# Reworked reciprocal-square-root chain on VectorE, with the side work interleaved between its steps rescheduled

A Trainium2 kernel in raw Bass, reviewed for correctness before it was run.

## The reference

~~~python
import numpy as np
import jax
import jax.numpy as jnp
def _softmax(x, axis=-1):
    return jax.nn.softmax(x, axis=axis)
def _gelu(x):
    return jax.nn.gelu(x, approximate=True)
def _silu(x):
    return jax.nn.silu(x)
def _sigmoid(x):
    return jax.nn.sigmoid(x)
def _layernorm(x, axis=-1, eps=1e-05):
    m = jnp.mean(x, axis=axis, keepdims=True)
    v = jnp.var(x, axis=axis, keepdims=True)
    return (x - m) / jnp.sqrt(v + eps)
def _scatter_add(tgt, idx, src, axis=0):
    return tgt.at[idx].add(src)
def _segment_sum(src, seg, n):
    return jax.ops.segment_sum(src, seg, n)
kernel_name = 'mk_gnn_preln_d1_gnn_r32_b36566'
def setup_inputs(seed: int=0):
    np.random.seed(seed)
    _w = jnp.asarray
    def _rec_inputs():
        import jax
        import jax.numpy as jnp
        _gk = jax.random.key(seed)
        x = -0.000202 + 1 * jax.random.normal(jax.random.fold_in(_gk, 1), (50000, 128), jnp.float32)
        src = jax.random.randint(jax.random.fold_in(_gk, 2), (25000,), 0, 50000, jnp.int32)
        dst = jax.random.randint(jax.random.fold_in(_gk, 3), (25000,), 0, 50000, jnp.int32)
        _o = jnp.argsort(dst, stable=True)
        src = src[_o]
        dst = dst[_o]
        edge_attr_32 = 0.000279952 + 1.00013 * jax.random.normal(jax.random.fold_in(_gk, 11), (25000, 32), jnp.float32)
        node_vec = jax.random.uniform(jax.random.fold_in(_gk, 13), (50000,), jnp.float32, 0.0, 0.999884)
        return (x, src, dst, edge_attr_32, node_vec)
    x, src, dst, edge_attr_32, node_vec = _rec_inputs()
    def _L0_gnn_setup():
        import jax, jax.numpy as jnp
        import numpy as np
        N_NODES = 50000
        N_EDGES = 20000
        HIDDEN = 128
        EDGE_DIM = 32
        def _init_linear(key, fan_in, fan_out):
            kw, kb = jax.random.split(key)
            bound = 1.0 / np.sqrt(fan_in)
            W = jax.random.uniform(kw, (fan_in, fan_out), jnp.float32, -bound, bound)
            b = jax.random.uniform(kb, (fan_out,), jnp.float32, -bound, bound)
            return (W, b)
        def _layernorm(x, gamma, beta, eps=1e-05):
            mu = jnp.mean(x, axis=-1, keepdims=True)
            var = jnp.mean(jnp.square(x - mu), axis=-1, keepdims=True)
            return (x - mu) * jax.lax.rsqrt(var + eps) * gamma + beta
        key = jax.random.key(seed)
        ks = jax.random.split(key, 10)
        node_features = jax.random.normal(ks[0], (N_NODES, HIDDEN), jnp.float32)
        edge_index = jax.random.randint(ks[1], (2, N_EDGES), 0, N_NODES, jnp.int64)
        edge_features = jax.random.normal(ks[2], (N_EDGES, EDGE_DIM), jnp.float32)
        coordination = jax.random.uniform(ks[3], (N_NODES,), jnp.float32)
        msg_in = 2 * HIDDEN + EDGE_DIM + 2
        upd_in = 2 * HIDDEN + 1
        mW1, mb1 = _init_linear(ks[4], msg_in, HIDDEN)
        mW2, mb2 = _init_linear(ks[5], HIDDEN, HIDDEN)
        uW1, ub1 = _init_linear(ks[6], upd_in, HIDDEN)
        uW2, ub2 = _init_linear(ks[7], HIDDEN, HIDDEN)
        ln_gamma = jnp.ones((HIDDEN,), jnp.float32)
        ln_beta = jnp.zeros((HIDDEN,), jnp.float32)
        return {'node_features': node_features, 'edge_index': edge_index, 'edge_features': edge_features, 'coordination': coordination, 'mW1': mW1, 'mb1': mb1, 'mW2': mW2, 'mb2': mb2, 'uW1': uW1, 'ub1': ub1, 'uW2': uW2, 'ub2': ub2, 'ln_gamma': ln_gamma, 'ln_beta': ln_beta}
    _L0_gnn_all = _L0_gnn_setup()
    _L0_gnn_in = {k: v for k, v in _L0_gnn_all.items() if k in ('mW1', 'mb1', 'mW2', 'mb2', 'uW1', 'ub1', 'uW2', 'ub2', 'ln_gamma', 'ln_beta')}
    del _L0_gnn_all
    return {'x': x, 'src': src, 'dst': dst, 'edge_attr_32': edge_attr_32, 'node_vec': node_vec, 'L0_gnn_mW1': _L0_gnn_in['mW1'], 'L0_gnn_mb1': _L0_gnn_in['mb1'], 'L0_gnn_mW2': _L0_gnn_in['mW2'], 'L0_gnn_mb2': _L0_gnn_in['mb2'], 'L0_gnn_uW1': _L0_gnn_in['uW1'], 'L0_gnn_ub1': _L0_gnn_in['ub1'], 'L0_gnn_uW2': _L0_gnn_in['uW2'], 'L0_gnn_ub2': _L0_gnn_in['ub2'], 'L0_gnn_ln_gamma': _L0_gnn_in['ln_gamma'], 'L0_gnn_ln_beta': _L0_gnn_in['ln_beta']}
def reference(x, src, dst, edge_attr_32, node_vec, L0_gnn_mW1, L0_gnn_mb1, L0_gnn_mW2, L0_gnn_mb2, L0_gnn_uW1, L0_gnn_ub1, L0_gnn_uW2, L0_gnn_ub2, L0_gnn_ln_gamma, L0_gnn_ln_beta):
    import jax
    import jax.numpy as jnp
    def _L0_gnn_ref(node_features, edge_index, edge_features, coordination, mW1, mb1, mW2, mb2, uW1, ub1, uW2, ub2, ln_gamma, ln_beta):
        import jax, jax.numpy as jnp
        import numpy as np
        N_NODES = 50000
        N_EDGES = 20000
        HIDDEN = 128
        EDGE_DIM = 32
        def _init_linear(key, fan_in, fan_out):
            kw, kb = jax.random.split(key)
            bound = 1.0 / np.sqrt(fan_in)
            W = jax.random.uniform(kw, (fan_in, fan_out), jnp.float32, -bound, bound)
            b = jax.random.uniform(kb, (fan_out,), jnp.float32, -bound, bound)
            return (W, b)
        def _layernorm(x, gamma, beta, eps=1e-05):
            mu = jnp.mean(x, axis=-1, keepdims=True)
            var = jnp.mean(jnp.square(x - mu), axis=-1, keepdims=True)
            return (x - mu) * jax.lax.rsqrt(var + eps) * gamma + beta
        n_nodes = node_features.shape[0]
        src, dst = (edge_index[0], edge_index[1])
        edge_input = jnp.concatenate([node_features[src], node_features[dst], edge_features, coordination[src][:, None], coordination[dst][:, None]], axis=-1)
        h = jax.nn.silu(edge_input @ mW1 + mb1)
        messages = h @ mW2 + mb2
        aggregated = jax.ops.segment_sum(messages, dst, num_segments=n_nodes)
        update_input = jnp.concatenate([node_features, aggregated, coordination[:, None]], axis=-1)
        u = jax.nn.silu(update_input @ uW1 + ub1)
        upd = u @ uW2 + ub2
        return _layernorm(node_features + upd, ln_gamma, ln_beta)
    edge_index = jnp.stack([src, dst])
    h = jnp.maximum(_layernorm(x, axis=-1), 0.0)
    x = x + _L0_gnn_ref(h, edge_index, edge_attr_32, node_vec, L0_gnn_mW1, L0_gnn_mb1, L0_gnn_mW2, L0_gnn_mb2, L0_gnn_uW1, L0_gnn_ub1, L0_gnn_uW2, L0_gnn_ub2, L0_gnn_ln_gamma, L0_gnn_ln_beta)
    return x
_drawn_inputs = setup_inputs
def setup_inputs(seed=0):
    import zlib
    import numpy as np
    out = dict(_drawn_inputs(seed))
    spreads = {'L0_gnn_ln_gamma': (1.0, 0.2), 'L0_gnn_ln_beta': (0.0, 0.1)}
    factors = {'edge_attr_32': 8.0,
     'node_vec': 8.0,
     'L0_gnn_mW1': 5.093,
     'L0_gnn_mb1': 34.836,
     'L0_gnn_mW2': 4.941,
     'L0_gnn_mb2': 51.506,
     'L0_gnn_ub1': 6.929}
    for name, (base, spread) in spreads.items():
        noise = np.random.default_rng([zlib.crc32(name.encode()), seed]).standard_normal(out[name].shape)
        drawn = base * np.exp(spread * noise) if base else spread * noise
        out[name] = jnp.asarray(drawn.astype(out[name].dtype))
    for name, factor in factors.items():
        out[name] = (out[name] * factor).astype(out[name].dtype)
    return out
~~~

## The kernel before

This version passed the check below.

Parts that the change does not touch are left out, as marked.

~~~python
from contextlib import ExitStack
import concourse.bass as bass
from concourse import mybir
P = 128
H = 128
EDGE_DIM = 32
NODES = 50000
EDGES = 25000
EPS = 1e-5
E_TILES = 4
E_STEP = E_TILES * P
EDGE_STEPS = -(-EDGES // E_STEP)
EDGES_PAD = EDGE_STEPS * E_STEP
N_TILES = 8
N_STEP = N_TILES * P
NODE_STEPS = -(-NODES // N_STEP)
NODES_PAD = NODE_STEPS * N_STEP
DUMMY = NODES_PAD
TABLE_ROWS = NODES_PAD + P
ROW = 1 + H
FEAT = 1 + EDGE_DIM + 1
SRC_ROW = 1 + EDGE_DIM + ROW
RING = 4
NEAR = 1024
SCATTER_LAG = 5
NODE_LAG = 6
ZERO_ROWS = 2048
ZERO_DMAS = NODES_PAD // ZERO_ROWS
CLEAR_ITS = 6
ZERO_REACH = 6
X_ON_VECTOR = 3
X_EARLY = 2
N_PARTS = 9 * N_TILES
PART_GROUPS = 1 + -(-NODE_STEPS // N_TILES)
ZERO_FIRST = 5
assert ZERO_REACH * N_STEP + NEAR <= ZERO_FIRST * ZERO_ROWS
MAGIC = 0x5F3759DF
NEWTON = 3
C_IDENT, C_LOWER, C_DUMMY, C_PLACE = 0, P, 2 * P, 2 * P + 1
EDGE_COLS = EDGES_PAD // P
C_COLS = C_PLACE + EDGE_COLS
WHOLE, EDGES_ONLY, NODES_ONLY = "whole", "edges", "nodes"
def wait(eng, semaphore, count):
    if isinstance(count, int) and count <= 0:
        return
    eng.wait_ge(semaphore, count)
def wait_apart(eng, semaphore, count, passed):
    if isinstance(count, int) and count <= 0:
        return
    eng.wait_ge(semaphore, count)
    eng.sem_inc(passed, 1)
class Step:
    def __init__(self, n, phase, quarter):
        self.n = n
        self.slot = phase % RING
        self.fills4 = quarter + phase // RING
        self.half = phase % 2
        self.fills2 = 2 * quarter + phase // 2
class Iteration:
    def __init__(self, mode, phase, quarter):
# ... lines 61 to 63 left out
        self.edges, self.nodes = mode != NODES_ONLY, mode != EDGES_ONLY
        self.lag = NODE_LAG if mode == WHOLE else 2
    def _step(self, shift, steps, present):
        n = self.n + shift
        if not present or (isinstance(n, int) and not 0 <= n < steps):
            return None
        return Step(n, self.phase + shift, self.quarter)
    def edge(self, shift):
        return self._step(shift, EDGE_STEPS, self.edges)
    def node(self, shift):
        return self._step(shift - self.lag, NODE_STEPS, self.nodes)
    def edges_upto(self, shift):
        if not self.edges:
            return EDGE_STEPS
        n = self.n + shift + 1
        return min(max(n, 0), EDGE_STEPS) if isinstance(n, int) else n
    def nodes_upto(self, shift):
        if not self.nodes:
            return 0
        n = self.n - self.lag + shift + 1
        return min(max(n, 0), NODE_STEPS) if isinstance(n, int) else n
    def stats_before(self):
        return self.n + (EDGE_STEPS if self.mode == NODES_ONLY else 0)
PIPELINES = {WHOLE: (NODE_LAG + 4, EDGE_STEPS - 2, NODE_STEPS + NODE_LAG + 3),
             EDGES_ONLY: (SCATTER_LAG + 4, EDGE_STEPS - 2, EDGE_STEPS + SCATTER_LAG),
# ... lines 89 to 100 left out
def gnn_layer(nc, rows, ends, dst_place, attr, node_vec, mW1, mb1, mW2, mb2, uW1, ub1, uW2, ub2,
              gamma, beta, consts, out):
    f32, bf16, i32 = mybir.dt.float32, mybir.dt.bfloat16, mybir.dt.int32
    ALU, ACT, AX = mybir.AluOpType, mybir.ActivationFunctionType, mybir.AxisListType
    ends_v = ends.rearrange("(s p t) c -> s p (t c)", p=P, t=E_TILES)
# ... lines 106 to 109 left out
    table = nc.dram_tensor("table", (TABLE_ROWS, H), f32, kind="Internal").ap()
    table_v = table[0:NODES_PAD, :].rearrange("(s p j) f -> s p (j f)", p=P, j=N_TILES)
    ctx = ExitStack()
    with ctx:
        def sb(name, shape, dt=f32):
            return ctx.enter_context(nc.sbuf_tensor(name, shape, dt))
        def pb(name, shape, dt=f32):
            return ctx.enter_context(nc.psum_tensor(name, shape, dt))
        def sem(name):
            return ctx.enter_context(nc.semaphore(name))
# ... lines 120 to 140 left out
        zeros = sb("zeros", [P, ZERO_ROWS])
        dst_all = sb("dst_all", [P, EDGE_COLS], i32)
        off_place, off_square = sb("off_place", [P, EDGE_COLS]), sb("off_square", [P, EDGE_COLS])
        off_most, off_max, near = sb("off_most", [P, 1]), sb("off_max", [1, 1]), sb("near", [1, 1], i32)
        end_idx = [sb(f"end_idx{b}", [P, E_TILES, 2], i32) for b in range(RING)]
        dst_row = [sb(f"dst_row{b}", [P, E_STEP], i32) for b in range(RING)]
        src_in = [sb(f"src_in{b}", [P, E_TILES, SRC_ROW]) for b in range(RING)]
        dst_in = [sb(f"dst_in{b}", [P, E_TILES, ROW]) for b in range(RING)]
        ends_norm = [sb(f"ends_norm{b}", [P, 2 * E_TILES, H]) for b in range(2)]
        ends_t, feat_t = sb("ends_t", [P, 2 * E_STEP]), sb("feat_t", [FEAT, E_STEP])
        hidden_e, msg, sums = sb("hidden_e", [P, E_STEP]), sb("msg", [P, E_STEP]), [sb(f"sums{b}", [P, E_TILES, H]) for b in range(RING)]
        equal = [sb(f"equal{b}", [P, E_TILES, P]) for b in range(RING)]
        upto, own_off = sb("upto", [P, E_TILES]), sb("own_off", [P, E_TILES])
        row_off = sb("row_off", [P, E_TILES])
        table_row = [sb(f"table_row{b}", [P, E_TILES], i32) for b in range(RING)]
        x_in = [sb(f"x_in{b}", [P, N_TILES, ROW]) for b in range(RING)]
        agg_in = [sb(f"agg_in{b}", [P, N_TILES, H]) for b in range(2)]
        x_norm = [sb(f"x_norm{b}", [P, N_TILES, H]) for b in range(2)]
        x_beta = [sb(f"x_beta{b}", [P, N_TILES, H]) for b in range(2)]
        h_t = [sb(f"h_t{b}", [P, N_STEP]) for b in range(2)]
        hidden_n = sb("hidden_n", [P, N_STEP])
        y_norm = [sb(f"y_norm{b}", [P, N_TILES, H]) for b in range(2)]
        scaled = sb("scaled", [P, N_TILES, H])
        y_out = [sb(f"y_out{b}", [P, N_TILES, H]) for b in range(2)]
        NS = 3 * N_TILES
        stats = sb("stats", [P, NS, 6])
        s_add, s_sub, s_m2, s_m2s, s_sq, var = (
            sb(n, [P, NS]) for n in ("s_add", "s_sub", "s_m2", "s_m2s", "s_sq", "var"))
        guess = sb("guess", [P, NS], i32)
        root = [sb(f"root{n}", [P, NS]) for n in range(NEWTON)]
        root_a, root_b = sb("root_a", [P, NS]), sb("root_b", [P, NS])
        mean = [sb(f"mean{b}", [P, NS]) for b in range(RING)]
        rstd = [sb(f"rstd{b}", [P, NS]) for b in range(RING)]
        minus = [sb(f"minus{b}", [P, NS]) for b in range(RING)]
        ps_t = pb("ps_t", [P, N_STEP])
        ps_hid = pb("ps_hid", [P, N_STEP])
        ps_upd = pb("ps_upd", [P, N_STEP])
        ps_e = pb("ps_e", [P, E_STEP])
        ps_f = pb("ps_f", [P, E_STEP])
        sp_passed, pool_passed = sem("sp_passed"), sem("pool_passed")
        consts_loaded, weights_loaded = sem("consts_loaded"), sem("weights_loaded")
        zeros_made, zero_first, zero_rest = sem("zeros_made"), sem("zero_first"), sem("zero_rest")
        near_known = sem("near_known")
        off_most_ready, off_row_ready = sem("off_most_ready"), sem("off_row_ready")
        weights_multiplied, weights_copied = sem("weights_multiplied"), sem("weights_copied")
        setup_ops, setup_ready, bias_spread = sem("setup_ops"), sem("setup_ready"), sem("bias_spread")
        parts_ready, parts_transposed, parts_copied = sem("parts_ready"), sem("parts_transposed"), sem("parts_copied")
        edge_loaded = [sem(f"edge_loaded{b}") for b in range(RING)]
        gathered = [sem(f"gathered{b}") for b in range(RING)]
        x_loaded = [sem(f"x_loaded{b}") for b in range(RING)]
        agg_loaded = [sem(f"agg_loaded{b}") for b in range(2)]
        stored = [sem(f"stored{b}") for b in range(2)]
        feat_joined, ends_norm_ready = sem("feat_joined"), sem("ends_norm_ready")
        ends_transposed, ends_copied = sem("ends_transposed"), sem("ends_copied")
        hidden_e_summed, hidden_e_ready = sem("hidden_e_summed"), sem("hidden_e_ready")
# ... lines 196 to 198 left out
        scattered = sem("scattered")
        x_beta_ready, x_norm_ready, x_norm_rest_ready = sem("x_beta_ready"), sem("x_norm_ready"), sem("x_norm_rest_ready")
        x_transposed, x_copied = sem("x_transposed"), sem("x_copied")
        hidden_n_summed, hidden_n_ready = sem("hidden_n_summed"), sem("hidden_n_ready")
        update_summed, y_norm_ready = sem("update_summed"), sem("y_norm_ready")
        scaled_ready, out_ready = sem("scaled_ready"), sem("out_ready")
        stat_ops, rstd_ready = sem("stat_ops"), sem("rstd_ready")
        block = ctx.enter_context(nc.Block())
        def near_flag(eng):
            eng.wait_ge(near_known, 1)
            return eng.value_load(near[0:1, 0:1], min_val=0, max_val=1)
        N_WEIGHTS = 16
        @block.sync
        def _(sp):
            sp.dma_start(dst_all[:, :], dst_place.rearrange("(p j) -> p j", p=P)).then_inc(consts_loaded, 16)
            sp.dma_start(const[:, :], consts).then_inc(consts_loaded, 16)
            loads = (
# ... lines 216 to 226 left out
                (coord[:, :, :], node_vec.rearrange("(s p j) -> p s j", p=P, j=N_TILES)))
            assert len(loads) == N_WEIGHTS
            for dst, source in loads:
                sp.dma_start(dst, source).then_inc(weights_loaded, 16)
# ... lines 231 to 238 left out
            def load_nodes(k):
                b = k.slot
                wait_apart(sp, x_norm_ready, k.n - RING + 1, sp_passed)
                wait_apart(sp, x_norm_rest_ready, k.n - RING + 1, sp_passed)
                wait_apart(sp, x_beta_ready, k.n - RING + 1, sp_passed)
                sp.dma_start(x_in[b][:, :, :].rearrange("p j f -> p (j f)"), rows_v[k.n]).then_inc(x_loaded[b], 16)
            def body(it):
                if isinstance(it.n, int) and it.n == 0:
                    for s in (it.edge(0), it.edge(1)):
                        if s:
# ... lines 249 to 252 left out
                if k := it.node(0):
                    b = k.half
                    reach = k.n + 2 if it.mode == WHOLE else EDGE_STEPS
                    wait_apart(sp, scattered, 16 * E_TILES * (min(reach, EDGE_STEPS) if isinstance(reach, int) else reach), sp_passed)
                    wait_apart(sp, hidden_n_summed, k.n - 1, sp_passed)
                    sp.dma_start(agg_in[b][:, :, :].rearrange("p j f -> p (j f)"), table_v[k.n]).then_inc(agg_loaded[b], 16)
                if k := it.node(-3):
                    b = k.half
                    wait_apart(sp, out_ready, k.n + 1, sp_passed)
                    sp.dma_start(out_v[k.n], y_out[b][:, :, :].rearrange("p j f -> p (j f)")).then_inc(stored[b], 16)
# ... lines 263 to 275 left out
        def _(pool):
            nc.gpsimd.memset(zeros[:, :], 0.0).then_inc(zeros_made, 1)
            def gather(s, t, side, dst):
                nc.gpsimd.indirect_dma_start(
                    out=dst, out_offset=None, in_=rows,
                    in_offset=bass.IndirectOffsetOnAxis(ap=end_idx[s.slot][:, t, side:side + 1], axis=0),
                ).then_inc(gathered[s.slot], 16)
            def body(it):
                new, old = it.edge(0), it.edge(-SCATTER_LAG)
                if new:
                    wait_apart(pool, edge_loaded[new.slot], (new.fills4 + 1) * 48, pool_passed)
                    wait_apart(pool, ends_norm_ready, new.n - RING + 1, pool_passed)
                    wait_apart(pool, ends_transposed, new.n - RING + 1, pool_passed)
                for t in range(E_TILES):
# ... lines 290 to 312 left out
        def _(pe):
# ... lines 314 to 337 left out
            def body(it):
                nxt, k, own, e, old = it.node(1), it.node(0), it.edge(-1), it.edge(-2), it.edge(-3)
                if k:
                    pe.wait_ge(x_copied, k.n + 1)
                    wait(pe, hidden_n_ready, k.n)
                    pe.wait_ge(agg_loaded[k.half], 16 * (k.fills2 + 1))
                    for j in range(N_TILES):
                        if j % E_TILES == 0:
# ... lines 346 to 351 left out
                if old:
                    pe.wait_ge(msg_ready, old.n + 1)
                    pe.wait_ge(equal_ready, old.n + 1)
                    wait(pe, ends_copied, it.edges_upto(-2))
                    for t in range(E_TILES):
                        last = nc.tensor.matmul(ps_f[:, cols(t)], equal[old.slot][:, t, :], msg[:, cols(t)], start=True, stop=True)
                    last.then_inc(sums_summed, 1)
                if e:
                    pe.wait_ge(ends_copied, e.n + 1)
                    wait(pe, msg_ready, e.n)
                    nc.tensor.matmul(ps_e[:, :], w_src[:, :], ends_t[:, 0:E_STEP], start=True, stop=False)
                    nc.tensor.matmul(ps_e[:, :], w_dst[:, :], ends_t[:, E_STEP:], start=False, stop=False)
                    nc.tensor.matmul(ps_e[:, :], w_feat[:, :], feat_t[:, :], start=False, stop=True).then_inc(hidden_e_summed, 1)
                if nxt:
                    pe.wait_ge(x_norm_ready, nxt.n + 1)
                    pe.wait_ge(x_norm_rest_ready, nxt.n + 1)
                    wait(pe, x_copied, nxt.n)
                    wait(pe, ends_copied, it.edges_upto(-2))
                    for j in range(N_TILES):
                        last = nc.tensor.transpose(ps_t[:, cols(j)], x_norm[nxt.half][:, j, :], ident)
                    last.then_inc(x_transposed, 1)
                if k:
                    pe.wait_ge(hidden_n_ready, k.n + 1)
                    for j in range(N_TILES):
                        if j % E_TILES == 0:
                            wait(pe, y_norm_ready, 2 * k.n - 1 + j // E_TILES)
                        nc.tensor.matmul(ps_upd[:, cols(j)], ones_rows[:, :], bias_rows[:, 1, :], start=True, stop=False)
                        nc.tensor.matmul(ps_upd[:, cols(j)], hidden_n[:, cols(j)], w_out[:, :], start=False, stop=False)
# ... lines 380 to 382 left out
                if e:
# ... lines 384 to 387 left out
                    last.then_inc(msg_summed, 1)
                if own:
                    pe.wait_ge(ends_norm_ready, own.n + 1)
                    wait(pe, ends_copied, own.n)
                    wait(pe, x_copied, it.nodes_upto(1))
                    for t in range(2 * E_TILES):
                        nc.tensor.transpose(ps_t[:, cols(t)], ends_norm[own.half][:, t, :], ident)
                    pe.wait_ge(edge_loaded[own.slot], (own.fills4 + 1) * 48)
                    pe.wait_ge(gathered[own.slot], (own.fills4 + 1) * 32 * E_TILES)
                    pe.wait_ge(feat_joined, own.n + 1)
                    wait(pe, sums_ready, it.edges_upto(-3))
                    for t in range(E_TILES):
                        last = nc.tensor.transpose(ps_f[:, cols(t)], src_in[own.slot][:, t, 0:P], ident)
                    last.then_inc(ends_transposed, 1)
            flag = near_flag(pe)
# ... lines 403 to 408 left out
        def _(act):
# ... lines 410 to 414 left out
            for g in range(PART_GROUPS):
                act.wait_ge(parts_transposed, g + 1)
                bank = (ps_t[0:N_PARTS, 0:E_STEP] if g % 2 == 0 else ps_t[0:N_PARTS, E_STEP:N_STEP]).bitcast(bf16)
                if g == 0:
                    dst, n = wc_rows[:, :, :], N_TILES
                else:
                    n = min(N_TILES, NODE_STEPS - (g - 1) * N_TILES)
                    dst = coord_t[:, (g - 1) * N_TILES:(g - 1) * N_TILES + n, :]
# ... lines 423 to 430 left out
            def body(it):
                if it.edges and isinstance(it.n, int) and it.n < CLEAR_ITS:
                    if it.n == 0:
                        act.wait_ge(zeros_made, 1)
                        tail = ZERO_DMAS * ZERO_ROWS
                        clear(tail, (TABLE_ROWS - tail) // P, zero_first)
                    for z in range(it.n * ZERO_DMAS // CLEAR_ITS, (it.n + 1) * ZERO_DMAS // CLEAR_ITS):
                        clear(z * ZERO_ROWS, ZERO_ROWS // P, zero_first if z < ZERO_FIRST else zero_rest)
                nxt, near_nxt, k, prev = it.node(2), it.node(1), it.node(0), it.node(-1)
                own, e, old = it.edge(-1), it.edge(-2), it.edge(-3)
                now, was = it.phase, (it.phase - 1) % RING
                def norm(dst, source, c, slot):
                    return nc.scalar.activation(dst, source, ACT.Identity, bias=minus[slot][:, c:c + 1], scale=rstd[slot][:, c:c + 1])
                if own:
                    act.wait_ge(rstd_ready, it.stats_before())
                    act.wait_ge(gathered[own.slot], (own.fills4 + 1) * 32 * E_TILES)
                    wait(act, ends_transposed, own.n - 1)
                    for t in range(E_TILES):
                        norm(ends_norm[own.half][:, E_TILES + t, :], dst_in[own.slot][:, t, 1:], E_TILES + t, was)
                if old:
                    act.wait_ge(msg_summed, old.n + 1)
                    wait(act, sums_summed, old.n)
                    nc.scalar.activation(msg[:, :], ps_e[:, :], ACT.Copy).then_inc(msg_ready, 1)
                if e:
                    act.wait_ge(ends_transposed, e.n + 1)
                    wait(act, hidden_e_summed, e.n)
                    nc.scalar.activation(ends_t[:, :], ps_t[:, :], ACT.Relu)
                    nc.scalar.activation(feat_t[:, :], ps_f[0:FEAT, :], ACT.Copy).then_inc(ends_copied, 1)
                if near_nxt:
                    act.wait_ge(rstd_ready, it.stats_before())
                    act.wait_ge(x_loaded[near_nxt.slot], 16 * (near_nxt.fills4 + 1))
                    for j in range(X_EARLY, N_TILES - X_ON_VECTOR):
                        last = norm(x_norm[near_nxt.half][:, j, :], x_in[near_nxt.slot][:, j, 1:], 2 * E_TILES + j, was)
                    last.then_inc(x_norm_ready, 1)
                if k:
                    act.wait_ge(hidden_n_summed, k.n + 1)
                    wait(act, update_summed, 2 * k.n)
                    nc.scalar.activation(hidden_n[:, :], ps_hid[:, :], ACT.Silu, bias=ub1_col[:, :]).then_inc(hidden_n_ready, 1)
                if old:
                    act.wait_ge(sums_summed, old.n + 1)
                    wait(act, scattered, 16 * E_TILES * (old.n - RING + 1))
                    nc.scalar.activation(sums[old.slot][:, :, :].rearrange("p t f -> p (t f)"), ps_f[:, :], ACT.Copy).then_inc(sums_ready, 1)
                if prev:
                    act.wait_ge(rstd_ready, it.stats_before() + 1)
                    act.wait_ge(update_summed, 2 * prev.n + 2)
                    wait(act, scaled_ready, prev.n - 1)
                    for j in range(N_TILES):
                        last = norm(y_norm[prev.half][:, j, :], ps_upd[:, j * P:(j + 1) * P], 2 * E_TILES + N_TILES + j, now)
                        if j % E_TILES == E_TILES - 1:
                            last.then_inc(y_norm_ready, 1)
                if near_nxt:
                    act.wait_ge(x_transposed, near_nxt.n + 1)
                    wait(act, update_summed, 2 * near_nxt.n - 2)
                    nc.scalar.activation(h_t[near_nxt.half][:, :], ps_t[:, :], ACT.Relu).then_inc(x_copied, 1)
                if e:
                    act.wait_ge(hidden_e_summed, e.n + 1)
                    wait(act, msg_summed, e.n)
                    nc.scalar.activation(hidden_e[:, :], ps_e[:, :], ACT.Silu, bias=mb1_col[:, :]).then_inc(hidden_e_ready, 1)
                if own:
                    for t in range(E_TILES):
                        last = norm(ends_norm[own.half][:, t, :], src_in[own.slot][:, t, FEAT:], t, was)
                    last.then_inc(ends_norm_ready, 1)
                if nxt:
                    act.wait_ge(rstd_ready, it.stats_before() + 1)
                    act.wait_ge(x_loaded[nxt.slot], 16 * (nxt.fills4 + 1))
                    wait(act, x_transposed, nxt.n - 1)
                    for j in range(X_EARLY):
                        norm(x_norm[nxt.half][:, j, :], x_in[nxt.slot][:, j, 1:], 2 * E_TILES + j, now)
            flag = near_flag(act)
            with act.If(flag > 0):
                run_pipeline(act, WHOLE, body)
            with act.Else():
                run_pipeline(act, EDGES_ONLY, body)
                run_pipeline(act, NODES_ONLY, body)
        STAT_OPS = 15
        VEC_AT = 18
        @block.vector
        def _(dve):
            V = nc.vector
            dve.wait_ge(consts_loaded, 32)
            V.tensor_tensor(off_place[:, :], dst_all[:, :], place, ALU.subtract).then_inc(setup_ops, 1)
            dve.wait_ge(setup_ops, 1)
            V.tensor_tensor(off_square[:, :], off_place[:, :], off_place[:, :], ALU.mult).then_inc(setup_ops, 1)
            dve.wait_ge(setup_ops, 2)
            V.tensor_reduce(off_most[:, :], off_square[:, :], AX.X, ALU.max).then_inc(off_most_ready, 1)
            V.tensor_copy(ident_b[:, :], ident)
            V.memset(bias_rows[:, :, :], 0.0)
            V.memset(ones_rows[:, :], 1.0)
            V.memset(wc_cols[:, :, :, :, :], 0.0).then_inc(setup_ops, 1)
            dve.wait_ge(off_row_ready, 1)
            V.tensor_reduce(off_max[:, :], ps_f[0:1, 0:P], AX.X, ALU.max).then_inc(setup_ops, 1)
            dve.wait_ge(setup_ops, 4)
            V.tensor_scalar(near[:, :], off_max[:, :], float(NEAR) ** 2, None, ALU.is_le).then_inc(near_known, 1)
            dve.wait_ge(weights_loaded, 16 * N_WEIGHTS)
            done = 4
            for part in range(3):
                c_from, w_from = (coord, w_coord_col[:, :]) if part == 0 else (coord_rest, wc_rest[:, part - 1:part])
                V.tensor_copy(wc_part[:, part:part + 1], w_from)
                V.tensor_copy(coord_part[:, :, :, part, :],
# ... lines 530 to 542 left out
            for part in range(3):
                V.tensor_copy(bias_part[:, :, part, :], bias_rest[:, :, part, :]).then_inc(setup_ops if part < 2 else setup_ready, 1)
                if part < 2:
                    done += 1
# ... lines 547 to 549 left out
                    done += 1
                    dve.wait_ge(setup_ops, done)
            def body(it):
                new, nxt, prev = it.edge(0), it.node(2), it.node(-1)
                own, near_nxt, done = it.edge(-2), it.node(1), it.node(-2)
                b, was = it.phase, (it.phase - 1) % RING
                HALF = N_TILES // 2
                def beside(n):
                    if own and n < E_TILES:
                        if n == 0:
                            dve.wait_ge(edge_loaded[own.slot], (own.fills4 + 1) * 48)
                            wait(dve, sums_summed, own.n - RING + 1)
                        last = V.scalar_tensor_tensor(
                            equal[own.slot][:, n, :], dst_row[own.slot][:, :].rearrange("p (j t) -> p t j", t=E_TILES)[:, n, :],
                            end_idx[own.slot][:, n, 1:2], lower, ALU.is_equal, ALU.mult, accum_out=upto[:, n:n + 1])
                        if n == E_TILES - 1:
                            last.then_inc(equal_ready, 1)
                            V.tensor_scalar(own_off[:, :], end_idx[own.slot][:, :, 1], dummy_row, None, ALU.subtract).then_inc(row_ops, 1)
                    if own and n == E_TILES + 1:
                        dve.wait_ge(row_ops, 2 * own.n + 1)
                        V.scalar_tensor_tensor(row_off[:, :], upto[:, :], 1.5, own_off[:, :], ALU.is_lt, ALU.mult).then_inc(row_ops, 1)
                    if own and n == E_TILES + 3:
                        dve.wait_ge(row_ops, 2 * own.n + 2)
                        wait(dve, scattered, 16 * E_TILES * (own.n - RING + 1))
                        V.tensor_scalar(table_row[own.slot][:, :], row_off[:, :], dummy_row, None, ALU.add).then_inc(rows_ready, 1)
                    if done and n in (12, 13):
                        part = slice(0, HALF) if n == 12 else slice(HALF, N_TILES)
                        dve.wait_ge(y_norm_ready, 2 * done.n + 2)
                        last = V.tensor_tensor(scaled[:, part, :], y_norm[done.half][:, part, :],
                                               gamma_b[:, :, :].broadcast_to([P, HALF, H]), ALU.mult)
                        if n == 13:
                            last.then_inc(scaled_ready, 1)
                    if done and n in (14, 15):
                        part = slice(0, HALF) if n == 14 else slice(HALF, N_TILES)
                        dve.wait_ge(scaled_ready, done.n + 1)
                        dve.wait_ge(x_beta_ready, done.n + 1)
                        wait(dve, stored[done.half], 16 * done.fills2)
                        last = V.tensor_tensor(y_out[done.half][:, part, :], scaled[:, part, :], x_beta[done.half][:, part, :], ALU.add)
                        if n == 15:
                            last.then_inc(out_ready, 1)
                    if near_nxt and n == VEC_AT:
                        dve.wait_ge(rstd_ready, it.stats_before())
                        wait(dve, x_transposed, near_nxt.n - 1)
                        for j in range(N_TILES - X_ON_VECTOR, N_TILES):
                            c = 2 * E_TILES + j
                            last = V.tensor_scalar(x_norm[near_nxt.half][:, j, :], x_in[near_nxt.slot][:, j, 1:],
                                                   rstd[was][:, c:c + 1], minus[was][:, c:c + 1], ALU.mult, ALU.add)
                        last.then_inc(x_norm_rest_ready, 1)
                    if prev and n in (16, 17):
                        part = slice(0, HALF) if n == 16 else slice(HALF, N_TILES)
                        wait(dve, out_ready, prev.n - 1)
                        last = V.tensor_tensor(x_beta[prev.half][:, part, :], x_in[prev.slot][:, part, 1:],
                                               beta_b[:, :, :].broadcast_to([P, HALF, H]), ALU.add)
                        if n == 17:
                            last.then_inc(x_beta_ready, 1)
                if not (new or nxt or prev):
                    for n in (16, 17, 12, 13, *range(12), 14, 15, VEC_AT):
                        beside(n)
                    return
                base = it.stats_before() * STAT_OPS
                lo = 0 if new else 2 * E_TILES if nxt else 2 * E_TILES + N_TILES
                hi = 2 * E_TILES + 2 * N_TILES if prev else 2 * E_TILES + N_TILES if nxt else 2 * E_TILES
                at = slice(lo, hi)
                for n in (16, 17):
                    beside(n)
                if nxt:
                    dve.wait_ge(x_loaded[nxt.slot], 16 * (nxt.fills4 + 1))
                    for j in range(N_TILES):
                        last = V.bn_stats(stats[:, 2 * E_TILES + j, :], x_in[nxt.slot][:, j, 1:])
                if new:
                    dve.wait_ge(gathered[new.slot], (new.fills4 + 1) * 32 * E_TILES)
                    V.tensor_copy(src_in[new.slot][:, :, 0:1], dst_in[new.slot][:, :, 0:1]).then_inc(feat_joined, 1)
                    for t in range(E_TILES):
                        V.bn_stats(stats[:, t, :], src_in[new.slot][:, t, FEAT:])
                        last = V.bn_stats(stats[:, E_TILES + t, :], dst_in[new.slot][:, t, 1:])
                for n in (12, 13):
                    beside(n)
                if prev:
                    for j in range(N_TILES):
                        if j % E_TILES == 0:
                            dve.wait_ge(update_summed, 2 * prev.n + 1 + j // E_TILES)
                        last = V.bn_stats(stats[:, 2 * E_TILES + N_TILES + j, :], ps_upd[:, j * P:(j + 1) * P])
                last.then_inc(stat_ops, 1)
                for n in (14, 15, VEC_AT):
                    beside(n)
                beside(0)
                dve.wait_ge(stat_ops, base + 1)
                V.tensor_tensor(s_add[:, at], stats[:, at, 1], stats[:, at, 4], ALU.add)
                V.tensor_tensor(s_sub[:, at], stats[:, at, 1], stats[:, at, 4], ALU.subtract)
                V.tensor_tensor(s_m2[:, at], stats[:, at, 2], stats[:, at, 5], ALU.add).then_inc(stat_ops, 1)
                beside(1)
                dve.wait_ge(stat_ops, base + 2)
                wait(dve, ends_norm_ready, it.edges_upto(-RING))
                wait(dve, x_norm_ready, it.nodes_upto(-2))
                V.scalar_tensor_tensor(s_sq[:, at], s_sub[:, at], 0.25, s_sub[:, at], ALU.mult, ALU.mult)
                V.tensor_scalar(mean[b][:, at], s_add[:, at], 0.5, None, ALU.mult)
                V.tensor_scalar(s_m2s[:, at], s_m2[:, at], 1.0 / H, EPS, ALU.mult, ALU.add).then_inc(stat_ops, 1)
                beside(2)
                dve.wait_ge(stat_ops, base + 3)
                V.tensor_tensor(var[:, at], s_m2s[:, at], s_sq[:, at], ALU.add).then_inc(stat_ops, 1)
                beside(3)
                dve.wait_ge(stat_ops, base + 4)
                V.tensor_scalar(guess[:, at], var[:, at].bitcast(i32), 1, None, ALU.logical_shift_right).then_inc(stat_ops, 1)
                beside(4)
                dve.wait_ge(stat_ops, base + 5)
                V.tensor_scalar(root[0][:, at].bitcast(i32), guess[:, at], -1, MAGIC, ALU.mult, ALU.add).then_inc(stat_ops, 1)
                op = 6
                for n in range(NEWTON):
                    result = root[n + 1] if n < NEWTON - 1 else rstd[b]
                    beside(5 + 2 * n)
                    dve.wait_ge(stat_ops, base + op)
                    V.tensor_tensor(root_a[:, at], root[n][:, at], root[n][:, at], ALU.mult).then_inc(stat_ops, 1)
                    beside(6 + 2 * n)
                    dve.wait_ge(stat_ops, base + op + 1)
                    V.scalar_tensor_tensor(root_b[:, at], root_a[:, at], -0.5, var[:, at], ALU.mult, ALU.mult).then_inc(stat_ops, 1)
                    dve.wait_ge(stat_ops, base + op + 2)
                    V.scalar_tensor_tensor(result[:, at], root_b[:, at], 1.5, root[n][:, at], ALU.add, ALU.mult).then_inc(stat_ops, 1)
                    op += 3
                dve.wait_ge(stat_ops, base + op)
                V.scalar_tensor_tensor(minus[b][:, at], mean[b][:, at], -1.0, rstd[b][:, at], ALU.mult, ALU.mult).then_inc(rstd_ready, 1)
                assert op == STAT_OPS
                beside(11)
            flag = near_flag(dve)
            with dve.If(flag > 0):
                run_pipeline(dve, WHOLE, body)
            with dve.Else():
                run_pipeline(dve, EDGES_ONLY, body)
                run_pipeline(dve, NODES_ONLY, body)
def kernel(x, src, dst, edge_attr_32, node_vec, L0_gnn_mW1, L0_gnn_mb1, L0_gnn_mW2, L0_gnn_mb2, L0_gnn_uW1,
           L0_gnn_ub1, L0_gnn_uW2, L0_gnn_ub2, L0_gnn_ln_gamma, L0_gnn_ln_beta):
    import numpy as np
    import concourse.bacc as bacc
    from concourse.bass_utils import run_bass_kernel_spmd
    x, node_vec, src, dst, attr = (np.asarray(a) for a in (x, node_vec, src, dst, edge_attr_32))
    vec = np.zeros(NODES_PAD, node_vec.dtype)
    vec[:NODES] = node_vec
    rows = np.zeros((NODES_PAD, ROW), x.dtype)
    rows[:NODES, 1:] = x
    rows[:NODES, 0] = node_vec
    ends = np.full((EDGES_PAD, 2), NODES, src.dtype)
    ends[:EDGES, 0] = src
    ends[:EDGES, 1] = dst
    dst_place = np.full(EDGES_PAD, NODES, dst.dtype)
    dst_place[:EDGES] = dst
# ... lines 694 to 706 left out
    args = [nc.dram_tensor(n, a.shape, mybir.dt.from_np(a.dtype), kind="ExternalInput").ap() for n, a in arrays.items()]
    out = nc.dram_tensor("out", (NODES_PAD, H), mybir.dt.float32, kind="ExternalOutput").ap()
    gnn_layer(nc, *args, out)
    result = run_bass_kernel_spmd(nc, [arrays], core_ids=[0])
    return result.results[0]["out"][:NODES]
~~~

## The change

The layer norms need 1/sqrt(var + eps) on VectorE each iteration, and every step of that chain waits for the step before it. The change folds the shift and subtract of the bit-trick guess into one multiply-add. It replaces three Newton steps by one third-order step and one Newton step, and drops the separate mean tiles by scaling `s_add` directly. The three x tiles that VectorE normalises move one by one into the gaps between chain steps. The output adds move ahead of the PSUM statistics, and the slot guards move to just before `rstd` is written.

~~~diff
--- before.py
+++ after.py
@@ -28,15 +28,15 @@
 ZERO_DMAS = NODES_PAD // ZERO_ROWS
 CLEAR_ITS = 6
 ZERO_REACH = 6
 X_ON_VECTOR = 3
+X_TILES_AT = (4, 6, 8)[:X_ON_VECTOR]
 X_EARLY = 2
 N_PARTS = 9 * N_TILES
 PART_GROUPS = 1 + -(-NODE_STEPS // N_TILES)
 ZERO_FIRST = 5
 assert ZERO_REACH * N_STEP + NEAR <= ZERO_FIRST * ZERO_ROWS
 MAGIC = 0x5F3759DF
-NEWTON = 3
 C_IDENT, C_LOWER, C_DUMMY, C_PLACE = 0, P, 2 * P, 2 * P + 1
 EDGE_COLS = EDGES_PAD // P
 C_COLS = C_PLACE + EDGE_COLS
 WHOLE, EDGES_ONLY, NODES_ONLY = "whole", "edges", "nodes"
@@ -165,12 +165,10 @@
         NS = 3 * N_TILES
         stats = sb("stats", [P, NS, 6])
         s_add, s_sub, s_m2, s_m2s, s_sq, var = (
             sb(n, [P, NS]) for n in ("s_add", "s_sub", "s_m2", "s_m2s", "s_sq", "var"))
-        guess = sb("guess", [P, NS], i32)
-        root = [sb(f"root{n}", [P, NS]) for n in range(NEWTON)]
-        root_a, root_b = sb("root_a", [P, NS]), sb("root_b", [P, NS])
-        mean = [sb(f"mean{b}", [P, NS]) for b in range(RING)]
+        guess, halley, root_a, root_b, root_c, root_d, newton_a, newton_b = (
+            sb(n, [P, NS]) for n in ("guess", "halley", "root_a", "root_b", "root_c", "root_d", "newton_a", "newton_b"))
         rstd = [sb(f"rstd{b}", [P, NS]) for b in range(RING)]
         minus = [sb(f"minus{b}", [P, NS]) for b in range(RING)]
         ps_t = pb("ps_t", [P, N_STEP])
         ps_hid = pb("ps_hid", [P, N_STEP])
@@ -501,10 +499,9 @@
                 run_pipeline(act, WHOLE, body)
             with act.Else():
                 run_pipeline(act, EDGES_ONLY, body)
                 run_pipeline(act, NODES_ONLY, body)
-        STAT_OPS = 15
-        VEC_AT = 18
+        STAT_OPS = 13
         @block.vector
         def _(dve):
             V = nc.vector
             dve.wait_ge(consts_loaded, 32)
@@ -567,9 +564,9 @@
                             V.tensor_scalar(own_off[:, :], end_idx[own.slot][:, :, 1], dummy_row, None, ALU.subtract).then_inc(row_ops, 1)
                     if own and n == E_TILES + 1:
                         dve.wait_ge(row_ops, 2 * own.n + 1)
                         V.scalar_tensor_tensor(row_off[:, :], upto[:, :], 1.5, own_off[:, :], ALU.is_lt, ALU.mult).then_inc(row_ops, 1)
-                    if own and n == E_TILES + 3:
+                    if own and n == E_TILES + 5:
                         dve.wait_ge(row_ops, 2 * own.n + 2)
                         wait(dve, scattered, 16 * E_TILES * (own.n - RING + 1))
                         V.tensor_scalar(table_row[own.slot][:, :], row_off[:, :], dummy_row, None, ALU.add).then_inc(rows_ready, 1)
                     if done and n in (12, 13):
@@ -586,25 +583,27 @@
                         wait(dve, stored[done.half], 16 * done.fills2)
                         last = V.tensor_tensor(y_out[done.half][:, part, :], scaled[:, part, :], x_beta[done.half][:, part, :], ALU.add)
                         if n == 15:
                             last.then_inc(out_ready, 1)
-                    if near_nxt and n == VEC_AT:
-                        dve.wait_ge(rstd_ready, it.stats_before())
-                        wait(dve, x_transposed, near_nxt.n - 1)
-                        for j in range(N_TILES - X_ON_VECTOR, N_TILES):
-                            c = 2 * E_TILES + j
-                            last = V.tensor_scalar(x_norm[near_nxt.half][:, j, :], x_in[near_nxt.slot][:, j, 1:],
-                                                   rstd[was][:, c:c + 1], minus[was][:, c:c + 1], ALU.mult, ALU.add)
-                        last.then_inc(x_norm_rest_ready, 1)
+                    if near_nxt and n in X_TILES_AT:
+                        j = N_TILES - X_ON_VECTOR + X_TILES_AT.index(n)
+                        c = 2 * E_TILES + j
+                        if n == X_TILES_AT[0]:
+                            dve.wait_ge(rstd_ready, it.stats_before())
+                            wait(dve, x_transposed, near_nxt.n - 1)
+                        last = V.tensor_scalar(x_norm[near_nxt.half][:, j, :], x_in[near_nxt.slot][:, j, 1:],
+                                               rstd[was][:, c:c + 1], minus[was][:, c:c + 1], ALU.mult, ALU.add)
+                        if n == X_TILES_AT[-1]:
+                            last.then_inc(x_norm_rest_ready, 1)
                     if prev and n in (16, 17):
                         part = slice(0, HALF) if n == 16 else slice(HALF, N_TILES)
                         wait(dve, out_ready, prev.n - 1)
                         last = V.tensor_tensor(x_beta[prev.half][:, part, :], x_in[prev.slot][:, part, 1:],
                                                beta_b[:, :, :].broadcast_to([P, HALF, H]), ALU.add)
                         if n == 17:
                             last.then_inc(x_beta_ready, 1)
                 if not (new or nxt or prev):
-                    for n in (16, 17, 12, 13, *range(12), 14, 15, VEC_AT):
+                    for n in (16, 17, 12, 13, 14, 15, *range(12)):
                         beside(n)
                     return
                 base = it.stats_before() * STAT_OPS
                 lo = 0 if new else 2 * E_TILES if nxt else 2 * E_TILES + N_TILES
@@ -621,55 +620,59 @@
                     V.tensor_copy(src_in[new.slot][:, :, 0:1], dst_in[new.slot][:, :, 0:1]).then_inc(feat_joined, 1)
                     for t in range(E_TILES):
                         V.bn_stats(stats[:, t, :], src_in[new.slot][:, t, FEAT:])
                         last = V.bn_stats(stats[:, E_TILES + t, :], dst_in[new.slot][:, t, 1:])
-                for n in (12, 13):
+                for n in (12, 13, 14, 15):
                     beside(n)
                 if prev:
                     for j in range(N_TILES):
                         if j % E_TILES == 0:
                             dve.wait_ge(update_summed, 2 * prev.n + 1 + j // E_TILES)
                         last = V.bn_stats(stats[:, 2 * E_TILES + N_TILES + j, :], ps_upd[:, j * P:(j + 1) * P])
                 last.then_inc(stat_ops, 1)
-                for n in (14, 15, VEC_AT):
-                    beside(n)
                 beside(0)
                 dve.wait_ge(stat_ops, base + 1)
-                V.tensor_tensor(s_add[:, at], stats[:, at, 1], stats[:, at, 4], ALU.add)
                 V.tensor_tensor(s_sub[:, at], stats[:, at, 1], stats[:, at, 4], ALU.subtract)
-                V.tensor_tensor(s_m2[:, at], stats[:, at, 2], stats[:, at, 5], ALU.add).then_inc(stat_ops, 1)
+                V.tensor_tensor(s_m2[:, at], stats[:, at, 2], stats[:, at, 5], ALU.add)
+                V.tensor_tensor(s_add[:, at], stats[:, at, 1], stats[:, at, 4], ALU.add).then_inc(stat_ops, 1)
                 beside(1)
                 dve.wait_ge(stat_ops, base + 2)
-                wait(dve, ends_norm_ready, it.edges_upto(-RING))
-                wait(dve, x_norm_ready, it.nodes_upto(-2))
                 V.scalar_tensor_tensor(s_sq[:, at], s_sub[:, at], 0.25, s_sub[:, at], ALU.mult, ALU.mult)
-                V.tensor_scalar(mean[b][:, at], s_add[:, at], 0.5, None, ALU.mult)
                 V.tensor_scalar(s_m2s[:, at], s_m2[:, at], 1.0 / H, EPS, ALU.mult, ALU.add).then_inc(stat_ops, 1)
                 beside(2)
                 dve.wait_ge(stat_ops, base + 3)
                 V.tensor_tensor(var[:, at], s_m2s[:, at], s_sq[:, at], ALU.add).then_inc(stat_ops, 1)
                 beside(3)
                 dve.wait_ge(stat_ops, base + 4)
-                V.tensor_scalar(guess[:, at], var[:, at].bitcast(i32), 1, None, ALU.logical_shift_right).then_inc(stat_ops, 1)
+                V.tensor_scalar(guess[:, at].bitcast(i32), var[:, at].bitcast(i32), -0.5, MAGIC, ALU.mult, ALU.add).then_inc(stat_ops, 1)
                 beside(4)
                 dve.wait_ge(stat_ops, base + 5)
-                V.tensor_scalar(root[0][:, at].bitcast(i32), guess[:, at], -1, MAGIC, ALU.mult, ALU.add).then_inc(stat_ops, 1)
-                op = 6
-                for n in range(NEWTON):
-                    result = root[n + 1] if n < NEWTON - 1 else rstd[b]
-                    beside(5 + 2 * n)
-                    dve.wait_ge(stat_ops, base + op)
-                    V.tensor_tensor(root_a[:, at], root[n][:, at], root[n][:, at], ALU.mult).then_inc(stat_ops, 1)
-                    beside(6 + 2 * n)
-                    dve.wait_ge(stat_ops, base + op + 1)
-                    V.scalar_tensor_tensor(root_b[:, at], root_a[:, at], -0.5, var[:, at], ALU.mult, ALU.mult).then_inc(stat_ops, 1)
-                    dve.wait_ge(stat_ops, base + op + 2)
-                    V.scalar_tensor_tensor(result[:, at], root_b[:, at], 1.5, root[n][:, at], ALU.add, ALU.mult).then_inc(stat_ops, 1)
-                    op += 3
-                dve.wait_ge(stat_ops, base + op)
-                V.scalar_tensor_tensor(minus[b][:, at], mean[b][:, at], -1.0, rstd[b][:, at], ALU.mult, ALU.mult).then_inc(rstd_ready, 1)
-                assert op == STAT_OPS
+                V.tensor_tensor(root_a[:, at], guess[:, at], guess[:, at], ALU.mult).then_inc(stat_ops, 1)
+                beside(5)
+                dve.wait_ge(stat_ops, base + 6)
+                V.tensor_tensor(root_b[:, at], root_a[:, at], var[:, at], ALU.mult).then_inc(stat_ops, 1)
+                beside(6)
+                dve.wait_ge(stat_ops, base + 7)
+                V.tensor_scalar(root_c[:, at], root_b[:, at], 0.375, -1.25, ALU.mult, ALU.add).then_inc(stat_ops, 1)
+                beside(7)
+                dve.wait_ge(stat_ops, base + 8)
+                V.tensor_tensor(root_d[:, at], root_c[:, at], root_b[:, at], ALU.mult).then_inc(stat_ops, 1)
+                beside(8)
+                dve.wait_ge(stat_ops, base + 9)
+                V.scalar_tensor_tensor(halley[:, at], root_d[:, at], 1.875, guess[:, at], ALU.add, ALU.mult).then_inc(stat_ops, 1)
+                beside(9)
+                dve.wait_ge(stat_ops, base + 10)
+                V.tensor_tensor(newton_a[:, at], halley[:, at], halley[:, at], ALU.mult).then_inc(stat_ops, 1)
+                beside(10)
+                dve.wait_ge(stat_ops, base + 11)
+                V.scalar_tensor_tensor(newton_b[:, at], newton_a[:, at], -0.5, var[:, at], ALU.mult, ALU.mult).then_inc(stat_ops, 1)
                 beside(11)
+                dve.wait_ge(stat_ops, base + 12)
+                wait(dve, ends_norm_ready, it.edges_upto(-RING))
+                wait(dve, x_norm_ready, it.nodes_upto(-2))
+                V.scalar_tensor_tensor(rstd[b][:, at], newton_b[:, at], 1.5, halley[:, at], ALU.add, ALU.mult).then_inc(stat_ops, 1)
+                dve.wait_ge(stat_ops, base + STAT_OPS)
+                V.scalar_tensor_tensor(minus[b][:, at], s_add[:, at], -0.5, rstd[b][:, at], ALU.mult, ALU.mult).then_inc(rstd_ready, 1)
             flag = near_flag(dve)
             with dve.If(flag > 0):
                 run_pipeline(dve, WHOLE, body)
             with dve.Else():
~~~

## The check

The check is the build for the chip, then a run in the instruction-level simulator with its race detector on. The run must end, and the outputs must be finite and agree with the reference within bounds. The ways it can end:

A. it passes
B. a data race: two accesses to the same memory (SBUF, PSUM or DRAM) that nothing orders, a PSUM bank conflict among them
C. a semaphore race: a wait that different increments can meet, or an increment or clear that is not ordered with a wait and can change what the wait sees
D. deadlock or hang: instructions wait on each other for ever, whether the build finds the cycle, the simulator stops, or the run times out
E. NaN or inf turns up in an output or on the way
F. wrong values: finite, but they differ from the reference by more than the check allows
G. a read of memory that was never written or still holds another tile's data, or an access out of bounds
H. the build refuses the kernel: no space, an operand or instruction that the hardware rules do not allow, or a check of the builder such as low-precision accumulation
I. the chip stops the program with an error

## The review, before the run

**Semaphore `stat_ops`.** Increments per iteration are: last `bn_stats` 1, `s_add` 2, `s_m2s` 3, `var` 4, `guess` 5, `root_a` 6, `root_b` 7, `root_c` 8, `root_d` 9, `halley` 10, `newton_a` 11, `newton_b` 12, `rstd` 13. `STAT_OPS = 13` matches, and `base` scales by the same constant. `minus` raises `rstd_ready` only, as before. Every iteration of the three pipelines that reaches this code makes all 13 increments, so `base` stays exact.

**Read-after-write on VectorE.** The Trainium skill's VectorE page says program order alone does not make a same-engine result visible. Each operand therefore needs a wait.
- `root_b` reads `root_a` behind base+6. `root_d` reads `root_c` behind base+8. `halley` reads `root_d` behind base+9.
- `rstd` reads `newton_b` behind base+12. `minus` reads `rstd` behind base+13.
- `s_add` now carries the increment for its group of three, so base+2 still covers `s_sub` and `s_m2`.

**`s_add` lives longer.** It is single-buffered and read by the last op, `minus`. The next iteration overwrites it only after that iteration's base+1. That count comes from a `bn_stats` issued after `minus` on the same in-order engine. Safe.

**Ring slots `rstd[b]`, `minus[b]`.** The guards now stand directly before the `rstd` write. At iteration i, `edges_upto(-RING)` asks for i-3 edges. That covers edge i-4, which ACT normalises with the old slot in iteration i-3. `nodes_upto(-2)` asks for i-lag-1 nodes, whose last `x_norm` batch is also ACT iteration i-3. Nothing earlier in the chain now writes a ring buffer, since `mean` is gone. Safe.

**x tiles.** `X_TILES_AT` is (4, 6, 8), so j is 5, 6, 7; ACT covers 0–1 and 2–4. The waits on `rstd_ready` and `x_transposed` stand at n=4, before all three writes. The increment is on n=8, so PE and the loader see all three. `beside(0)` to `beside(11)` are all still called once.

**Row ops.** `own_off` at n=3, `row_off` at n=5, `table_row` at n=9. The waits 2n+1 and 2n+2 keep their order. No x tile shares an index with a row op.

**Output adds.** Items 14 and 15 run before the PSUM statistics. They wait for `scaled_ready`, `x_beta_ready` and `stored[done.half]`. `scaled_ready` comes from the same engine just before. The store awaited is the one SP issues in iteration i-1, which does not need VectorE's iteration-i statistics. No PSUM ordering leaned on `out_ready`: PE's rewrite of `ps_upd` waits for `y_norm_ready`, and ACT reaches that only after `rstd_ready`.

**Deadlock.** PE's x transpose in iteration i waits for `x_norm_rest_ready`, now raised midway through the chain. Before n=8, VectorE waits on PE for the previous iteration's `update_summed`, and otherwise on gathers and loads already under way. ACT waits for `x_transposed` only after it has waited for this iteration's `rstd_ready`. The later guards look three iterations back. No cycle.

**Drain path.** The order 16, 17, 12–15, 0–11 still runs `scaled` before `y_out`. `near_nxt` never occurs without `nxt` or `prev`, so no x tile depends on this path.

**Numerics.** (0.375t - 1.25)t + 1.875 with t = var·y² is the third-order step. A 3.4% guess error becomes about 2.5·0.034³ ≈ 1e-4, then 1.5·1e-8 after Newton, at fp32 level. `minus` = s_add·(-0.5)·rstd equals -mean·rstd.

**Least trusted place.** `var[:, at].bitcast(i32), -0.5, MAGIC` mixes a float and an int immediate on an int32 input. The skill's pages put the arithmetic and the immediates in fp32. Bit values near 1e9 round by 64 or so, under 1e-5 relative, which the later steps absorb. The old int32 multiply-add already used this conversion, including the write through a bitcast view. Padding rows have var = 1e-5, and their guess stays positive and finite.

**Space.** Eight small tiles replace ten. All new tiles use the same `at` range, so no unwritten column is read.

Chances: A 90%, B 2%, C 1%, D 2%, E 1%, F 2%, G 0.5%, H 1%, I 0.5%.

Forecast: A.

## The result

The version passed the check.

## Why

The change touches the arithmetic of the inverse root, its count of semaphore steps, its buffers, the place of the slot guards, and the places where side work runs. Each holds for a reason that can be read in the code. The pass shows only that the check found nothing wrong on the path that was run.

**The count.** Twelve increments go from `last.then_inc(stat_ops, 1)` to `newton_b`. The `rstd` write is the thirteenth, and `minus` raises only `rstd_ready`. So `STAT_OPS = 13` agrees with `base = it.stats_before() * STAT_OPS`. A constant left at 15 would have made the first iteration's wait before `minus`, `base + STAT_OPS`, ask for 15, where only 13 increments could have arrived, and VectorE would have stopped. A constant too small would have let later waits pass early.

**Read after write on one engine.** The Trainium skill's page on VectorE says that the pipeline drain does not make a result visible to the next instruction. Each operand of the new chain therefore needs a wait that covers its writer, and each has one. `root_d` reads `root_c` after `base + 8`, and `halley` reads `root_d` after `base + 9`. `minus` reads `rstd` after `base + STAT_OPS`. Dropping that last wait would have been the easy slip, since no beside work separates the two instructions.

**Moved guards.** `wait(dve, ends_norm_ready, it.edges_upto(-RING))` and the `x_norm_ready` wait now stand before the `rstd` write. That is early enough, because `rstd[b]` and `minus[b]` are the only ring buffers the chain writes. At iteration i they ask for i-3 edges, and in the whole pipeline for i-7 nodes. ACT finishes both in iteration i-3, the last that reads slot i-4. One line later they would no longer have stood before the `rstd` write.

**`s_add` without a ring.** `mean` had four slots and `s_add` has one. Its last reader is `minus`. The next write waits for an increment by a statistics instruction issued after `minus` on the same in-order engine.

**x tiles.** They run at steps 4, 6 and 8, as tiles 5, 6 and 7, under waits placed at the first. The increment is on the last one. An increment on the first tile would have let PE transpose tiles not yet written.

**Output adds.** They need `x_beta_ready` for `done`, which the previous iteration raised. They also need a store that SP issues in iteration i-1. Neither depends on the statistics they now precede.

**Numerics.** With t = var·y², the third-order factor is 1.875 - 1.25t + 0.375t². A guess off by 3.4% leaves about 1e-4, and the Newton step leaves about 1.5e-8. The guess loses its low bits because bit patterns near 1e9 exceed 2^24. A spacing of 64 or 128 in 2^23 is about 1e-5, which the two steps absorb. An immediate of -0.5 truncated to the integer 0 would have made every guess the same. The agreement with the reference speaks against that, and the skill's page on scalar operands calls an immediate fp32.

**Not settled.** The result does not say whether the run took the `WHOLE` branch or the pair in `Else`. The margin of the value check is not shown either. Any gain in speed was not run.

## On a chip

The guess relies on fp32 arithmetic over int32 bit patterns above 2^24 and on the conversion back to int32. The skill's VectorE page says integers are converted and exact only below 2^24, but nothing shown gives the chip's rounding on that write, though the two later steps leave ample room for it. Chip timing was not run.

## The review in hindsight

The forecast was right. What decided it was the full list of thirteen increments set against `STAT_OPS = 13`, with operands of the chain paired with their waits, and the check that both guards still precede the first ring write.

The deadlock paragraph has two loose spots. "ACT waits for `x_transposed` only after it has waited for this iteration's `rstd_ready`" holds only where `prev` exists. In the whole pipeline, at iterations 5 and 6, `near_nxt` exists and `prev` does not, so ACT waits for `x_transposed` with VectorE's chain still open. There is still no cycle, because VectorE needs nothing from ACT's current iteration to reach step 8 or the end of the chain.

The list of VectorE's waits before step 8 is also short. It leaves out `sums_summed` at step 0, which PE meets three iterations back, and `x_transposed` at step 4, which PE meets two back. It also leaves out `y_norm_ready` at steps 12 and 13, which run before step 0 and which ACT meets one iteration back. All three are safe, but the conclusion needed them.

## What to carry to other kernels

When a chain of dependent VectorE steps is rewritten, count the increments again, compare them with the constant that scales the base, and pair each operand with the wait that covers its writer.

When a guard moves later, find the first write to the memory it protects and check that the guard still precedes it. When a ring buffer gives way to a single one, find its last reader and what holds back the next write.

When work moves between steps, list every wait ahead of its increment, including for the first and last iterations where some stages are absent.
